# A change to a kernel

A Trainium2 kernel in raw Bass. Each change is traced through the code before it is run; then its result is given, and at the end why.

## The inputs

From the reference program:

~~~python
kernel_name = 'mk_gnn_preln_d4_gnn_r32_772ee2'
~~~

The reference program's inputs, by name, type and shape:

~~~text
x: float32 [3125, 96]
src: int32 [53125]
dst: int32 [53125]
edge_attr_4: float32 [53125, 4]
L0_gnn_W_in: float32 [96, 96]
L0_gnn_b_in: float32 [96]
L0_gnn_gcn_W: float32 [3, 96, 96]
L0_gnn_gcn_b: float32 [3, 96]
L0_gnn_W_out: float32 [96, 96]
L0_gnn_b_out: float32 [96]
L1_gnn_W_node: float32 [96, 96]
L1_gnn_b_node: float32 [96]
L1_gnn_g_node: float32 [96]
L1_gnn_beta_node: float32 [96]
L1_gnn_W_edge: float32 [4, 96]
L1_gnn_b_edge: float32 [96]
L1_gnn_g_edge: float32 [96]
L1_gnn_beta_edge: float32 [96]
L1_gnn_W_msg: float32 [288, 96]
L1_gnn_b_msg: float32 [96]
L1_gnn_g_msg: float32 [96]
L1_gnn_beta_msg: float32 [96]
L2_gnn_W: float32 [96, 96]
L2_gnn_att_src: float32 [96]
L2_gnn_att_dst: float32 [96]
L2_gnn_bias: float32 [96]
L3_gnn_Wl: float32 [96, 96]
L3_gnn_bl: float32 [96]
L3_gnn_Wr: float32 [96, 96]
L3_gnn_gamma: float32 [96]
L3_gnn_beta: float32 [96]
~~~

## The kernel

This version passes the check below. Parts that the changes do not touch are left out, as marked.

~~~python
import concourse.bass as bass
import numpy as np
from concourse import mybir
from contextlib import ExitStack
DT = mybir.dt
ALU = mybir.AluOpType
ACT = mybir.ActivationFunctionType
AX = mybir.AxisListType
N, E, D, DE = 3125, 53125, 96, 4
P = 125
B = N // P
T = E // P
W = 20
NWIN = -(-N // W)
NPAD = N + 1
U = 12
S = -(-(T + NWIN - 1) // U) * U
# ... lines 18 to 21 left out
RC, RR = 5, T // 5
ROUND = 12582912.0
G = 5
NG = B // G
STAT_GROUPS = [(i * 2000, 4, 500) for i in range(26)] + [(52000, 3, 375)]
# ... lines 27 to 29 left out
NCH = T // G
BY_PE = 5
GROUPS = (NCH - BY_PE) // 4
SHARES = ((0, 7), (7, 13), (13, 19), (19, B))
HOT_SLOTS = 14
LENT = 19
LENT_AT = {1: (0, 1, 2), 4: (3,), 6: (4,), 8: (5,)}
ZW = 340
ZERO_GROUPS = T * D // ZW // 5
EDGE_PRODUCTS = 2 * NG + 3 * (len(PB) + 1)
# ... lines 40 to 44 left out
SLOTS = 6
ESLOTS = 3
NEG_SLOPE, SOFTMAX_EPS = 0.2, 1e-16
# ... lines 48 to 53 stand in the diff
    fp32, fp16, bf16, i32, i16, u32 = DT.float32, DT.float16, DT.bfloat16, DT.int32, DT.int16, DT.uint32
    ctx = ExitStack()
    with ctx:
        def sb(name, shape, dt):
            return ctx.enter_context(nc.sbuf_tensor(name, shape, dt))
        def sem(name):
            return ctx.enter_context(nc.semaphore(name))
        def carver(region):
            at = [0]
            def take(lanes, words):
                piece = region[0:lanes, at[0]:at[0] + words]
                at[0] += words
                assert at[0] <= region.shape[1], at[0]
                return piece
# ... lines 68 to 81 stand in the diff
        SETUP = 12600
        X = sb("X", [P, B, D], fp32)
        AR = sb("arena", [128, 9125], fp32)
        ident = sb("ident", [P, P], fp32)
# ... lines 86 to 92 stand in the diff
        lnm = sb("lnm", [P, B], fp32)
        lnv = sb("lnv", [P, B], fp32)
        row_of = sb("row_of", [P, 2, B], i32)
        bn_rows = sb("bn_rows", [P, 2, D], fp32)
# ... lines 97 to 103 stand in the diff
        rows_i = take(1, 2 * T).bitcast(i32).rearrange("p (r t) -> p r t", r=2)
        cols = take(RR, 3 * RC).rearrange("p (r c) -> p r c", r=3)
        e_dst = take(RR, RC * P).bitcast(i32)
        e_src = take(RR, RC * P).bitcast(i32)
        f_q, f_r = take(RR, RC * P), take(RR, RC * P)
        sel = take(RR, RC * S // 2).bitcast(fp16).rearrange("p (c s) -> p c s", c=RC)
        sel_a = take(RR, S // 2).bitcast(fp16)
        tq = take(RR, 4 * RC * P // 2 ).bitcast(fp16).rearrange("p (q c i) -> p q c i", q=4, c=RC)
        wrow = take(P, S)
        trow = take(P, S)
        take = carver(AR)
# ... lines 115 to 117 left out
        slot_table = take(1, S // U * REGS).bitcast(i32).rearrange("p (g r) -> p g r", r=REGS)
        steps_upto = take(1, 2 * P).bitcast(i32)
# ... lines 120 to 122 left out
        run_ring = take(P, 2 * T).bitcast(i32).rearrange("p (r t) -> p r t", r=2)
        node_edge, counted = take(P, 2 * B), take(P, 2 * B)
        run_last = take(P, 1).bitcast(i32)
# ... lines 126 to 132 left out
        onehotR = [words[:, r * (B * W // 2):(r + 1) * (B * W // 2)].bitcast(fp16)
                   for words, n in ((hotsR, 8), (below_words, HOTS - 8)) for r in range(n)]
        def hot(s):
            return s % HOTS
        iota_n = X[:, :, :].rearrange("p b c -> p (b c)").bitcast(i16)[:, 0:3126]
# ... lines 138 to 144 stand in the diff
        Z = take(P, 4 * G * D).rearrange("p (s k c) -> p s k c", s=4, k=G)
        dst_last = take(P, 1).bitcast(i32)
# ... lines 147 to 150 left out
        dst_sb = QB[:, :, :, :].rearrange("p s k c -> p (s k c)")[:, 0:T].bitcast(i32)
# ... lines 152 to 154 left out
        CT_lent = CT[:, LENT:B, 0:N]
        take = carver(CT_words[:, LENT * NPAD // 2:])
        ea = take(DE + 1, 4 * G * P).rearrange("p (s w) -> p s w", s=4)
# ... lines 158 to 166 stand in the diff
        take = carver(AR)
        HS = take(P, B * (D + 1)).rearrange("p (b c) -> p b c", b=B)
# ... lines 169 to 176 left out
        cmax, dst_lin, dst_abs = (take(P, B) for _ in range(3))
        deg = sb("deg", [P, B], fp32)
        valid = sb("valid", [P, B], fp32)
        a_src, a_dst = valid[:, :], dinv[:, :]
        dst_first = sb("dst_first", [P, 1], i32)
        H = AR[0:P, 0:2400].rearrange("p (b c) -> p b c", c=D)
        SPL = AR[0:P, 2400:4800].bitcast(fp16).rearrange("p (s b c) -> p s b c", s=2, c=D)
        SPB = AR[0:P, 2400:4800].bitcast(fp16).rearrange("p (b c) -> p b c", c=2 * D)
        take = carver(AR[:, 4800:6000])
# ... lines 186 to 192 left out
        Y = AR[0:P, 2400:4800].rearrange("p (b c) -> p b c", c=D)
# ... lines 194 to 225 left out
        d_zero = [sem(f"d_zero{k}") for k in range(5)]
        zeros_set = sem("zeros_set")
        nf_stored, nf_back = sem("nf_stored"), sem("nf_back")
        sums_here = [sem(f"sums_here{g}") for g in range(NG)]
# ... lines 230 to 232 left out
        ct_done, ct_stored, ct_back = sem("ct_done"), sem("ct_stored"), sem("ct_back")
        split_p, src_loaded, src_read = sem("split_p"), sem("src_loaded"), sem("src_read")
# ... lines 235 to 242 left out
        ld_idx = sem("ld_idx")
        ld_d = [sem(f"ld_d{k}") for k in range(2)]
        st_s = [sem(f"st_s{k}") for k in range(2)]
        rows_here = [sem(f"rows_here{k}") for k in range(4)]
        pq_ready, p_stored, q_stored, q_first, d_scattered = (
            sem("pq_ready"), sem("p_stored"), sem("q_stored"), sem("q_first"), sem("d_scattered"))
        pre_psum, pre_relu, src_in, z_ready, q_step, s_step, y_done, sq_done, sq_summed, rpart_psum = (
            sem("pre_psum"), sem("pre_relu"), sem("src_in"), sem("z_ready"), sem("q_step"), sem("s_step"), sem("y_done"),
            sem("sq_done"), sem("sq_summed"), sem("rpart_psum"))
        last_idx, tails_hot, lanes_iota = sem("last_idx"), sem("tails_hot"), sem("lanes_iota")
        ld_dst, ld_last, node_part_done, layer_done = sem("ld_dst"), sem("ld_last"), sem("node_part_done"), sem("layer_done")
# ... lines 254 to 256 left out
        def chunks(eng, body):
            for c in range(5):
                body(0, c)
            with eng.Fori(0, (NCH - 9) // 4) as it:
                for c in range(5, 9):
                    body(it, c)
            for c in range(5, 9):
                body((NCH - 9) // 4, c)
        def ring(it, c, n):
            return c % n, it * (4 // n) + c // n
        def gathers_upto(it, c):
            slot, used = ring(it, c, 4)
            if isinstance(it, int) and it == 0 and c < BY_PE:
                return 16 * G * (used + 1)
            return used * (16 * (G - 1)) + 16 * (G - 1) + (32 if slot == 0 else 16)
        def share_at(it, c):
            if isinstance(it, int):
                return (0, c - 1) if it == 0 and 1 <= c < BY_PE else None
            return it + 1, c - BY_PE
        def hot_slot(q, b):
            return b - SHARES[q][0] + q % 2 * (HOT_SLOTS // 2)
        def before(it, c, end=NCH):
            return not isinstance(it, int) or 4 * it + c < end
        ld_edges, ld_rows, ld_w, ld_x, ld_p = sem("ld_edges"), sem("ld_rows"), sem("ld_w"), sem("ld_x"), sem("ld_p")
# ... lines 281 to 283 left out
        dve_chain = sem("dve_chain")
# ... lines 285 to 301 left out
        out_ready, stored = sem("out_ready"), sem("stored")
        block = ctx.enter_context(nc.Block())
        @block.sync
        def _(sp):
# ... lines 306 to 309 left out
            with nc.allow_non_contiguous_dma(reason="the last dst of each run"):
                sp.dma_start(run_last, dst_runs[:, T - 1:T]).then_inc(ld_edges, 16)
            for k in range(8):
# ... lines 313 to 321 stand in the diff
                sp.dma_start(tile, dram).then_inc(ld_e, 16)
            sp.wait_ge(zeros_set, 1)
            sp.wait_ge(attr_ones, 1)
            for i, (e0, tiles, n) in enumerate(STAT_GROUPS):
# ... lines 326 to 328 left out
                    sp.dma_start(attr[32 * t:32 * t + DE, i % 2, 0:n], edge_attr_T[:, e0 + t * n:e0 + t * n + n]).then_inc(ld_attr[i % 2], 16)
                if i in LENT_AT:
# ... lines 331 to 345 stand in the diff
            sp.dma_start(WT[D:128, 2, :], weights_T[10, 0:128 - D]).then_inc(ld_w, 16)
# ... lines 347 to 360 stand in the diff
                sp.dma_start(ea[0:DE, slot, :], edge_attr_T[:, bass.ds(i * (G * P), G * P)]).then_inc(ld_ea[slot], 16)
            def load_dst(it, c):
                slot, i = c % 2, it * 4 + c
                if isinstance(i, int) and i == 0:
                    sp.wait_ge(y_free, 1)
                    sp.wait_ge(d_scattered, 16 * B)
# ... lines 367 to 380 stand in the diff
                if before(it, c + 1):
                    load_dst(it, c + 1)
                if c == BY_PE + 2 and not isinstance(it, int):
                    load_src(it + 2)
                if c == BY_PE - 1:
                    load_src(1)
                if c >= 2:
                    store(it, c - 2)
# ... lines 389 to 397 stand in the diff
            store((NCH - 9) // 4, 8)
# ... lines 399 to 421 stand in the diff
            pool.iota(iota_n, pattern=[[1, 3126]], base=0, channel_multiplier=0).then_inc(pool_consts, 1)
            pool.iota(node_id[:, :], pattern=[[P, B]], base=0, channel_multiplier=1,
# ... lines 424 to 436 left out
            pool.memset(zeros[:, :], 0.0).then_inc(zeros_set, 1)
            pool.wait_ge(win_tables, 2)
            for q in range(2):
                for b in range(B):
# ... lines 441 to 443 left out
                    pool.indirect_dma_start(out=run_ring[:, n % 2, :], out_offset=None, in_=dst_runs,
                                            in_offset=bass.IndirectOffsetOnAxis(ap=row_of[:, q, b:b + 1].bitcast(u32), axis=0)
# ... lines 446 to 452 left out
            for g in range(NG):
                bl = slice(G * g, G * g + G)
                pool.wait_ge(means_known, g + 1)
                pool.tensor_tensor(H[:, bl, :], X[:, bl, :], lnm[:, bl].unsqueeze(2).to_broadcast([P, G, D]), ALU.add).then_inc(means_off, 1)
            pool.wait_ge(last_idx, 1)
            for k in range(5):
                pool.wait_ge(d_zero[k], 16 * ZERO_GROUPS)
            for b in range(B):
                if b % G == 0:
                    pool.wait_ge(prod_used, EDGE_PRODUCTS + b // G + 1)
# ... lines 463 to 475 stand in the diff
                reach(pool, sq_done, i - 3)
                for k in range(G if i < BY_PE else G - 1):
                    pool.indirect_dma_start(out=Z[:, slot, k, :], out_offset=None, in_=P_dram,
                                            in_offset=bass.IndirectOffsetOnAxis(ap=src_idx[:, i * G + k:i * G + k + 1].bitcast(u32), axis=0)
                                            ).then_inc(rows_here[slot], 16)
            pool.wait_ge(sq_summed, NCH)
            pool.iota(iota_f, pattern=[[1, P]], base=0, channel_multiplier=0,
                      allow_small_or_imprecise_dtypes=True).then_inc(lanes_iota, 1)
            for k in range(2):
                pool.wait_ge(st_s[k], 16 * (NCH // 2 + (k == 0)))
            pool.wait_ge(last_idx, 1)
            for b in range(B):
                pool.indirect_dma_start(out=H[:, b, :], out_offset=None, in_=S_dram,
                                        in_offset=bass.IndirectOffsetOnAxis(ap=row_of[:, 1, b:b + 1].bitcast(u32), axis=0)
                                        ).then_inc(sums_here[b // G], 16)
            pool.wait_ge(msg_scale, 1)
            for g in range(NG):
                bl = slice(G * g, G * g + G)
                pool.tensor_tensor(Y[:, bl, :], deg[:, bl].unsqueeze(2).to_broadcast([P, G, D]), bn_rows[:, 0:1, :].to_broadcast([P, G, D]),
                                   ALU.mult).then_inc(shifted, 1)
                pool.wait_ge(shifted, 2 * g + 1)
                pool.tensor_tensor(X[:, bl, :], X[:, bl, :], Y[:, bl, :], ALU.add).then_inc(shifted, 1)
# ... lines 498 to 505 left out
            for g in range(BY_DVE, NG):
                h = H[:, G * g:G * g + G, :]
                pool.tensor_tensor(h, h, bn_rows[:, 1:2, :].to_broadcast([P, G, D]), ALU.mult).then_inc(scaled_by_pool, 1)
                pool.wait_ge(scaled_by_pool, 2 * (g - BY_DVE) + 1)
                pool.tensor_tensor(h, h, bn_rows[:, 0:1, :].to_broadcast([P, G, D]), ALU.add).then_inc(scaled_by_pool, 1)
        @block.vector
        def _(dve):
            chain = [0]
            def link(ins):
                chain[0] += 1
                ins.then_inc(dve_chain, 1)
                dve.wait_ge(dve_chain, chain[0])
# ... lines 518 to 523 left out
            floor_div(r_w1[:, T - 1:T], rows_i[:, 1, T - 1:T], W)
            link(dve.tensor_tensor(r_d[:, 0:T - 1], r_w0[:, 1:T], r_w0[:, 0:T - 1], ALU.subtract))
            link(dve.tensor_tensor(r_d[:, T - 1:T], r_w1[:, T - 1:T], r_w0[:, T - 1:T], ALU.subtract))
# ... lines 527 to 530 left out
            link(dve.tensor_tensor(r_o, r_o, iota_s[0:1, 0:T], ALU.add))
            link(dve.memset(r_next, 30000.0))
            link(dve.tensor_copy(r_next[:, 0:T - 1], r_o[:, 1:T]))
# ... lines 534 to 562 left out
            for h in range(2):
                s = slice(h * HALF, (h + 1) * HALF)
# ... lines 565 to 591 left out
            for g in range(NG):
                bl = slice(G * g, G * g + G)
                dve.tensor_tensor(X[:, bl, :], X[:, bl, :], lnv[:, bl].unsqueeze(2).to_broadcast([P, G, D]), ALU.mult).then_inc(x_normed, 1)
            dve.wait_ge(runs_counted, 2 * B)
            link(dve.tensor_scalar(counted, counted, 0.5, 0.5 * T, ALU.mult, ALU.add))
            link(dve.scalar_tensor_tensor(upto_pos[:, :, :], upto_pos[:, :, :], float(T),
# ... lines 598 to 602 left out
            for own in CT_own:
                link(dve.tensor_tensor(own, own, identb[:, :].unsqueeze(1).to_broadcast([P, own.shape[1], P]), ALU.add))
            dve.engine_nop().then_inc(ct_done, 1)
            n_prod, n_chain, n_ready = [0], [0], [0]
            def over_blocks(v, nb=B):
                return v.unsqueeze(2).to_broadcast([P, nb, D])
            def over_nodes(v, nb=B):
                return v.to_broadcast([P, nb, D])
# ... lines 611 to 614 left out
            def products(use):
                for g in range(NG):
                    dve.wait_ge(prod_psum, n_prod[0] + 1)
                    use(slice(G * g, G * g + G), PO[n_prod[0] % 2][0:P, :, 0:D], g)
                    n_prod[0] += 1
                dve.wait_ge(prod_used, n_prod[0])
            def deviations(bl, nb):
                link(dve.tensor_reduce(lnm[:, bl], X[:, bl, :], AX.X, ALU.add))
                link(dve.tensor_scalar(lnm[:, bl], lnm[:, bl], -1.0 / D, None, ALU.mult))
                link(dve.tensor_tensor(H[:, bl, :], X[:, bl, :], over_blocks(lnm[:, bl], nb), ALU.add))
                link(dve.tensor_tensor(Y[:, bl, :], H[:, bl, :], H[:, bl, :], ALU.mult))
                link(dve.tensor_reduce(lnv[:, bl], Y[:, bl, :], AX.X, ALU.add))
            def layer_norm(known=False):
                if not known:
                    deviations(slice(0, B), B)
                dve.tensor_scalar(lnv[:, :], lnv[:, :], 1.0 / D, LN_EPS, ALU.mult, ALU.add).then_inc(var_ready, 1)
                rsqrt(lnv[:, :])
                for g in range(NG):
                    bl = slice(G * g, G * g + G)
                    ins = dve.scalar_tensor_tensor(H[:, bl, :], H[:, bl, :], 0.0, over_blocks(lnv[:, bl], G), ALU.max, ALU.mult)
                    ins.then_inc(h_ready, 1)
                    n_ready[0] += 1
            def blocks_of(k):
                n0, nn = PB[k]
                return slice(n0 // P, (n0 + nn) // P), nn // P
            def peaks(k):
                bl, nb = blocks_of(k)
                link(dve.tensor_reduce(row_top[:, bl], H[:, bl, :], AX.X, ALU.max))
            def scaled(k):
                bl, nb = blocks_of(k)
                link(dve.tensor_tensor(TMP[k], H[:, bl, :], over_blocks(dinv[:, bl], nb), ALU.mult))
            LATE = len(PB) - 2
            def find_scale():
# ... lines 648 to 656 left out
                link(dve.tensor_scalar(top.bitcast(i32), top.bitcast(i32), EXPONENT, None, ALU.bitwise_and))
# ... lines 658 to 660 left out
            def split(scale, scaled_first):
                reach(dve, agg_psum, len(PB) * n_split[0])
                n_split[0] += 1
                for k in range(len(PB)):
                    bl, nb = blocks_of(k)
                    v = TMP[k] if scaled_first else H[:, bl, :]
# ... lines 667 to 677 left out
            n_prod[0] += NG
# ... lines 679 to 683 left out
            dve.wait_ge(ld_p, 16 * 4)
            for l in range(3):
                find_scale()
# ... lines 687 to 693 stand in the diff
                    dve.wait_ge(prod_used, n_prod[0] + 1)
                    link(dve.tensor_tensor(TMP[k], TMP[k], over_nodes(ROWS[:, l:l + 1, :], nb), ALU.add))
                    ins = dve.scalar_tensor_tensor(H[:, bl, :], TMP[k], 0.0, H[:, bl, :], ALU.max, ALU.add)
# ... lines 697 to 710 left out
            link(dve.tensor_scalar(ecols[:, 3:5], ecols[:, 3:5], 1.0 / E, None, ALU.mult))
# ... lines 712 to 727 left out
            def deviations_summed(g):
                bl = slice(G * g, G * g + G)
                dve.wait_ge(off_squares, g + 1)
                link(dve.tensor_reduce(lnv[:, bl], Y[:, bl, :], AX.X, ALU.add))
            products(to_x)
            deviations_summed(NG - 1)
# ... lines 734 to 740 left out
            def sum_nodes(v, row):
                dve.tensor_reduce(row, v.rearrange("p b c -> p c b"), AX.X, ALU.add).then_inc(y_ready, 1)
                n_bn[0] += 1
                dve.wait_ge(bn_sum, n_bn[0])
            def batch_norm(v, square, gamma, beta, use):
# ... lines 746 to 754 left out
                for g in range(NG):
                    bl = slice(G * g, G * g + G)
# ... lines 757 to 766 left out
            link(dve.tensor_scalar(lnm[:, :], upto_pos[:, 0, :], 1.0, 0.0, ALU.subtract, ALU.max))
            dve.tensor_copy(row_of[:, 1, :], lnm[:, :]).then_inc(last_idx, 1)
# ... lines 769 to 777 stand in the diff
            link(dve.tensor_scalar(lnm[:, :], lnm[:, :], -float(T), None, ALU.mult))
            link(dve.tensor_tensor(lnm[:, :], lnm[:, :], upto_pos[:, 0, :], ALU.add))
# ... lines 780 to 782 left out
            products(copy_to(Y))
            dve.engine_nop().then_inc(pq_ready, 1)
            link(dve.tensor_reduce(top, Y.rearrange("p b c -> p (b c)"), AX.X, ALU.max, apply_absolute_value=True))
# ... lines 786 to 791 left out
            link(dve.tensor_scalar(top.bitcast(i32), top.bitcast(i32), EXPONENT, None, ALU.bitwise_and))
            link(dve.tensor_scalar(p_scales[:, 1:2], top, 2.0 ** -14, None, ALU.mult))
            link(dve.reciprocal(p_scales[:, 0:1], p_scales[:, 1:2]))
            link(dve.tensor_scalar(PH[:, 0, :, :], Y, p_scales[:, 0:1], None, ALU.mult))
# ... lines 796 to 802 stand in the diff
                    dve.wait_ge(src_loaded, g * 16 + 16)
                    reach(dve, src_hots, g * B)
                    if isinstance(g, int):
                        dve.wait_ge(d_scattered, 16 * B)
                    dve.tensor_copy(src_16, src_32).then_inc(src_read, 1)
# ... lines 808 to 812 left out
            def step_q(it, c, k):
                slot, i = c % 2, it * 4 + c
# ... lines 815 to 817 left out
                prev = QB[:, slot, k - 1, :] if k else QB[:, 1 - slot, G - 1, :]
                dve.wait_ge(q_step, i * G + k)
                dve.scalar_tensor_tensor(QB[:, slot, k, :], prev, same[:, bass.ds(i * G + k, 1)], Dr[:, slot, k, :],
                                         ALU.mult, ALU.add).then_inc(q_step, 1)
            def step_s(it, c, k):
                (slot, used), i, y = ring(it, c, 2), it * 4 + c, Z[:, c % 4, k, :]
                if k == 0:
                    dve.wait_ge(y_done, i + 1)
                    reach(dve, st_s[slot], used * 16)
                if isinstance(i, int) and i + k == 0:
                    dve.tensor_copy(SO[:, 0, 0, :], y).then_inc(s_step, 1)
                    return
                prev = SO[:, slot, k - 1, :] if k else SO[:, 1 - slot, G - 1, :]
                dve.wait_ge(s_step, i * G + k)
                dve.scalar_tensor_tensor(SO[:, slot, k, :], prev, same[:, bass.ds(i * G + k, 1)], y,
                                         ALU.mult, ALU.add).then_inc(s_step, 1)
            def edge_step(it, c):
                (slot, used), i, z = ring(it, c, 4), it * 4 + c, Z[:, c % 4, :, :]
# ... lines 836 to 839 left out
                if isinstance(i, int) and i < BY_PE:
                    dve.wait_ge(rows_here[slot], gathers_upto(it, c))
                    dve.tensor_tensor(z, psR[c % 2], z, ALU.add).then_inc(src_in, 1)
                else:
                    dve.tensor_copy(z[:, G - 1, :], psR[c % 2][:, G - 1, :]).then_inc(last_rows, 1)
                    dve.wait_ge(rows_here[slot], gathers_upto(it, c))
                    dve.tensor_tensor(z[:, 0:G - 1, :], psR[c % 2][:, 0:G - 1, :], z[:, 0:G - 1, :], ALU.add).then_inc(src_in, 1)
                    dve.wait_ge(last_rows, i - (BY_PE - 1))
                dve.wait_ge(ld_d[c % 2], ring(it, c, 2)[1] * 16 + 16)
# ... lines 849 to 856 left out
            for k in range(G):
                step_s((NCH - 9) // 4, 8, k)
            mean, scale = bn_rows[:, 0, :], bn_rows[:, 1, :]
            dve.wait_ge(s_step, T)
            dve.wait_ge(sq_summed, NCH)
# ... lines 862 to 867 left out
            dve.wait_ge(st_s[1], 16 * (NCH // 2))
            for b in range(B):
                dve.tensor_scalar(tail_hot[b], iota_f, lnv[:, b:b + 1], None, ALU.is_equal).then_inc(tails_hot, 1)
            def tails(bl, ps, g):
# ... lines 872 to 878 stand in the diff
            link(dve.tensor_scalar(sq_row, sq_row, 1.0 / E, None, ALU.mult))
            for g in range(NG):
                dve.wait_ge(sums_here[g], 16 * G)
                for b in range(G * g, G * g + G):
                    dve.scalar_tensor_tensor(H[:, b, :], H[:, b, :], valid[:, b:b + 1], TAILS[:, b, :], ALU.mult, ALU.add
                                             ).then_inc(block_sums, 1)
            dve.wait_ge(node_sum, 1)
            link(dve.tensor_scalar(mean, PS[0:P, 0:D], 1.0 / E, None, ALU.mult))
# ... lines 887 to 890 left out
            link(dve.tensor_tensor(scale, scale, ROWS[:, 2, :], ALU.mult))
            link(dve.tensor_tensor(msq, mean, scale, ALU.mult))
            dve.tensor_tensor(mean, ROWS[:, 3, :], msq, ALU.subtract).then_inc(msg_scale, 1)
            dve.engine_nop().then_inc(layer_done, 1)
            dve.wait_ge(block_sums, B)
            for g in range(NG):
                bl = slice(G * g, G * g + G)
                link(dve.tensor_tensor(H[:, bl, :], H[:, bl, :], over_nodes(bn_rows[:, 1:2, :], G), ALU.mult))
            def squares_summed(g):
                bl = slice(G * g, G * g + G)
                dve.wait_ge(x_dev_sq, g + 1)
                link(dve.tensor_reduce(lnv[:, bl], Y[:, bl, :], AX.X, ALU.add))
            for g in range(NG):
                bl = slice(G * g, G * g + G)
                dve.wait_ge(shifted, 2 * g + 2)
                link(dve.tensor_tensor(X[:, bl, :], X[:, bl, :], H[:, bl, :], ALU.add))
                link(dve.tensor_reduce(lnm[:, bl], X[:, bl, :], AX.X, ALU.add))
                link(dve.tensor_scalar(lnm[:, bl], lnm[:, bl], -1.0 / D, None, ALU.mult))
                dve.tensor_tensor(H[:, bl, :], X[:, bl, :], over_blocks(lnm[:, bl], G), ALU.add).then_inc(x_dev, 1)
                if g:
                    squares_summed(g - 1)
            squares_summed(NG - 1)
            dve.wait_ge(x_dev, NG)
            layer_norm(known=True)
            dve.wait_ge(ld_p, 16 * 12)
            dve.wait_ge(ld_w, 240)
            link(dve.tensor_copy(W3[:, 0:D], WT[0:D, 0, :]))
            for k in range(2):
                link(dve.tensor_tensor(sq_row[0:D, :], WT[0:D, 0, :], ROWS[0:D, k, :], ALU.mult))
# ... lines 920 to 943 left out
            def greatest(j):
                k, i = STEPS[j]
                n0, nn = DST[k]
# ... lines 947 to 953 stand in the diff
                if i == B - 1:
                    reach(dve, acc_T, k)
                dve.scalar_tensor_tensor(acc[:, 0:nn] if i == B - 1 else side[:, 0:nn], counts, key, side[:, 0:nn],
                                         ALU.min, ALU.max).then_inc(max_step, 1)
            def dst_terms(k):
                n0, nn = DST[k]
                nc_, bl = nn // P, slice(n0 // P, (n0 + nn) // P)
# ... lines 961 to 968 left out
            def weights(j):
# ... lines 970 to 972 left out
                dve.scalar_tensor_tensor(att[:, j % SLOTS, 0:nn], EXPS[j % ESLOTS][:, 0:nn], WEIGHT_BOUND, CT[:, i, n0:n0 + nn],
                                         ALU.min, ALU.mult).then_inc(w_done, 1)
            def normalized(k):
# ... lines 976 to 981 left out
                dve.tensor_tensor(OX[:, 0:nc_, :], OX[:, 0:nc_, :], over_nodes(ROWS[:, 2:3, :], nc_), ALU.add).then_inc(ox_ready, 1)
            def add_attention(k):
                n0, nn = DST[k]
                bl = slice(n0 // P, (n0 + nn) // P)
# ... lines 986 to 1004 left out
            for own in CT_own:
                link(dve.tensor_tensor(own, own, identb[:, :].unsqueeze(1).to_broadcast([P, own.shape[1], P]), ALU.subtract))
# ... lines 1007 to 1009 left out
            for k in range(len(PB)):
                bl, nb = blocks_of(k)
                link(dve.tensor_scalar(SPB[:, bl, 0:D], H[:, bl, :], LN_SCALE, None, ALU.mult))
                dve.scalar_tensor_tensor(SPB[:, bl, D:2 * D], H[:, bl, :], LN_SCALE, SPB[:, bl, 0:D], ALU.mult, ALU.subtract
# ... lines 1014 to 1016 left out
            def own_part(bl, ps, g):
                dve.tensor_tensor(H[:, bl, :], ps, over_nodes(ROWS[:, 3:4, :], G), ALU.add).then_inc(prod_used, 1)
            products(own_part)
            square_row = DEV_SUMS[:, 0, 0:1, :]
            shift_row, mean_row, var_row = ROWS[:, 2:3, :], bn_rows[:, 0:1, :], bn_rows[:, 1:2, :]
            def mean_part(k, bl, nb, ps):
                dve.tensor_tensor(TMP[k], ps, over_blocks(lnm[:, bl], nb), ALU.mult).then_inc(prod_used, 1)
                dve.wait_ge(prod_used, n_prod[0] + 1)
                link(dve.tensor_tensor(H[:, bl, :], TMP[k], H[:, bl, :], ALU.add))
                if k == 0:
                    dve.tensor_reduce(bn_rows[:, 0, :], H[:, bl, :].rearrange("p b c -> p c b"), AX.X, ALU.add).then_inc(range_sum, 1)
# ... lines 1028 to 1030 left out
                link(dve.tensor_tensor(TMP[k], H[:, bl, :], over_nodes(shift_row, nb), ALU.subtract))
# ... lines 1032 to 1038 left out
            dve.wait_ge(ld_p, 16 * 14)
# ... lines 1040 to 1047 left out
            link(dve.tensor_tensor(var_row, var_row, ROWS[:, 0:1, :], ALU.mult))
            link(dve.tensor_tensor(mean_row, mean_row, var_row, ALU.mult))
            dve.tensor_tensor(mean_row, ROWS[:, 1:2, :], mean_row, ALU.subtract).then_inc(scale_ready, 1)
            dve.wait_ge(scale_ready, 1)
            for g in range(NG):
# ... lines 1053 to 1058 left out
                dve.scalar_tensor_tensor(X[:, bl, :], H[:, bl, :], 0.0, X[:, bl, :], ALU.max, ALU.add).then_inc(out_ready, 1)
        @block.tensor
        def _(pe):
# ... lines 1062 to 1094 left out
            for g in range(S // U):
                _, regs = nc.values_load_multi_w_load_instructions(
# ... lines 1097 to 1133 left out
            def feature_matmuls(i):
                _, tiles, n = STAT_GROUPS[i]
# ... lines 1136 to 1250 left out
            def pre(it, c):
                (slot, used), i = ring(it, c, 4), it * 4 + c
                pe.wait_ge(ld_ea[slot], used * 16 + 16)
# ... lines 1254 to 1294 left out
            pe.wait_ge(s_step, T)
# ... lines 1296 to 1371 left out
        def _(act):
# ... lines 1373 to 1377 left out
            def transposes():
                if n_prod[0]:
                    act.wait_ge(prod_psum, n_prod[0])
                for g in range(NG):
# ... lines 1382 to 1385 left out
            def ones_row():
                act.activation(TB[D:D + 1, :], ones[D:D + 1, 0:1].to_broadcast([1, N]), ACT.Copy).then_inc(tb_ones, 1)
            def feature_sums(i):
                _, tiles, n = STAT_GROUPS[i]
# ... lines 1390 to 1411 left out
            def clear(k):
                act.activation(slots[k], ones[0:P, 0:1].to_broadcast([P, B * W]), ACT.Copy, scale=0.0).then_inc(slot_free, 1)
# ... lines 1414 to 1431 left out
            for w in range(NWIN):
                if w % 8 == 0:
                    n = min(8, NWIN - 1 - w)
                    _, upto = nc.values_load_multi_w_load_instructions(
# ... lines 1436 to 1443 left out
                act.activation(CT[:, :, w * W:w * W + n], slots[w % BANKS].rearrange("p (b w) -> p b w", b=B)[:, :, 0:n], ACT.Copy
# ... lines 1445 to 1448 left out
                if n_rows < 2 * B and w >= ROWS_FROM and (w % 3 == 2 or w >= ROWS_DENSE and w % 3 == 0):
                    count_row(n_rows)
# ... lines 1451 to 1457 stand in the diff
                    act.activation(lnv[:, :], lnv[:, :], ACT.Sqrt).then_inc(x_std, 1)
                elif w >= 99 and 2 * (w // 3 - 33) + w % 3 < B:
# ... lines 1460 to 1463 left out
            for g in range(NG):
                act.wait_ge(prod_psum, n_prod[0] + 1)
                act.activation(H[:, G * g:G * g + G, :], PO[n_prod[0] % 2][0:P, :, 0:D], ACT.Relu).then_inc(prod_used, 1)
# ... lines 1467 to 1473 left out
            n_prod[0] += NG
            for g in range(NG):
                act.wait_ge(means_off, g + 1)
                act.activation(Y[:, G * g:G * g + G, :], H[:, G * g:G * g + G, :], ACT.Square).then_inc(off_squares, 1)
# ... lines 1478 to 1484 stand in the diff
                act.activation(NF[:, G * g:G * g + G, :], PO[n_prod[0] % 2][0:P, :, 0:D], ACT.Relu).then_inc(prod_used, 1)
                n_prod[0] += 1
# ... lines 1487 to 1510 left out
            for g in range(NG):
                act.wait_ge(x_dev, g + 1)
                act.wait_ge(shifted, 2 * g + 2)
                act.activation(Y[:, G * g:G * g + G, :], H[:, G * g:G * g + G, :], ACT.Square).then_inc(x_dev_sq, 1)
            n_prod[0] += NG
            root(lnv[:, :])
            transposes()
            n_prod[0] += NG
            def rows_to_sbuf(k):
                nn = DST[k][1]
                reach(act, att_added, B * (k - 1))
                for n, (r, row) in enumerate(((1, abs_row), (0, lin_row))):
                    act.wait_ge(row_psum, 2 * k + n + 1)
                    act.activation(dst_rows[:, k % 2, r, 0:nn], row[:, 0:nn], ACT.Copy).then_inc(row_sbuf, 1)
# ... lines 1525 to 1566 left out
            for k, (n0, nn) in enumerate(PB):
                act.wait_ge(agg_psum, n_agg[0] + 1)
                reach(act, prod_psum, n_prod[0] + NG + k - 1)
# ... lines 1570 to 1573 left out
def layout(i):
    def c(a):
        return np.ascontiguousarray(a)
    zeros = np.zeros(D, np.float32)
    gcn = "L0_gnn_gcn_"
    weights = [i["L0_gnn_W_in"].T, *(i[gcn + "W"][k].T for k in range(3)), i["L0_gnn_W_out"].T, i["L1_gnn_W_node"],
# ... lines 1580 to 1584 left out
    return dict(x=c(i["x"]), dst_tiles=c(i["dst"].reshape(T, P)), src_tiles=c(i["src"].reshape(T, P)),
                dst_lanes=c(i["dst"].reshape(T, P).T), dst_runs=c(i["dst"].reshape(P, T)),
                src_runs=c(i["src"].reshape(P, T)),
                src_last_steps=c(i["src"].reshape(P, T).T[G - 1::G].reshape(1, NCH * P)[:, np.r_[0:NCH * P, 0:4 * P]]),
# ... lines 1589 to 1602 left out
~~~

## The check

Each version is built for the chip and then run in the instruction-level simulator with its race detector on. The run must end, and the outputs must be finite and agree with the reference within bounds. A version can fail by a data race, a semaphore race, a deadlock, NaN or inf, wrong values, a read of memory that it has not written, or a refusal by the build. The simulator fills memory that was never written with NaN and refuses most reads of bytes that still belong to an earlier tile.

## Change 1, to the kernel above

~~~diff
--- before.py
+++ after.py
@@ -48,6 +48,8 @@
 EXPONENT = 0x7F800000
 LN_SCALE = 4096.0
 BY_DVE = 3
+LANES = (slice(0, 120), slice(120, 125))
+FULL = 128
 ROWS_FROM, ROWS_DENSE = 14, 137
 def build_program(nc, x, dst_tiles, src_tiles, dst_lanes, dst_runs, src_runs, src_last_steps, edge_attr_T, weights_T,
                   weights_msg_edge, edge_W, edge_cols, bias_rows, out):
@@ -68,14 +70,15 @@
             return take
         P_dram = nc.dram_tensor("src_part", [N, D], fp32).ap()
         Q_dram = nc.dram_tensor("dst_part", [N, D], fp32).ap()
-        F_dram = nc.dram_tensor("dst_part_at_first_edge", [E, D], fp32).ap()
-        S_dram = nc.dram_tensor("running_sums", [E, D], fp32).ap()
+        F_dram = nc.dram_tensor("dst_part_at_first_edge", [FULL * T, D], fp32).ap()
+        S_dram = nc.dram_tensor("running_sums", [FULL * T, D], fp32).ap()
         NF_dram = nc.dram_tensor("node_part", [N, D], fp32).ap()
         CT_dram = nc.dram_tensor("lent_counts", [P, B - LENT, N], fp16).ap()
-        F_runs = F_dram.rearrange("(p j) c -> p j c", p=P)
-        S_runs = S_dram.rearrange("(p j) c -> p j c", p=P)
-        CT = sb("counts_T", [P, B, NPAD], fp16)
-        CT_words = CT[:, :, :].rearrange("p b n -> p (b n)").bitcast(fp32)
+        F_runs = F_dram.rearrange("(p j) c -> p j c", p=FULL)
+        S_runs = S_dram.rearrange("(p j) c -> p j c", p=FULL)
+        CT_all = sb("counts_T", [FULL, B, NPAD], fp16)
+        CT = CT_all[0:P, :, :]
+        CT_words = CT_all[:, :, :].rearrange("p b n -> p (b n)").bitcast(fp32)
         NWORDS = B * NPAD // 2
         CT_own = [CT[:, :, :].rearrange("p b n -> p (b n)")[:, 0:(B - 1) * (NPAD + P)].rearrange("p (b w) -> p b w", b=B - 1)[:, :, 0:P],
                   CT[:, B - 1:B, (B - 1) * P:B * P]]
@@ -86,7 +89,8 @@
         identb = sb("identb", [P, P], bf16)
         ones = sb("ones", [P, P], fp32)
         WT = sb("weights", [128, 8, D], fp32)
-        ROWS = sb("node_row_params", [P, 4, D], fp32)
+        ROWS_all = sb("node_row_params", [FULL, 4, D], fp32)
+        ROWS = ROWS_all[0:P, :, :]
         node_id = sb("node_id", [P, B], fp32)
         upto_pos = sb("edges_upto", [P, 2, B], fp32)
         dinv = sb("dinv", [P, B], fp32)
@@ -97,7 +101,7 @@
         W3 = sb("W3", [D, D + 2], fp32)
         eW = sb("eW", [96 + DE + 1, D], fp32)
         ecols = sb("ecols", [D, 6], fp32)
-        zeros = sb("zeros", [P, ZW], fp32)
+        zeros = sb("zeros", [FULL, ZW], fp32)
         esum = sb("esum", [D, 2, len(STAT_GROUPS)], fp32)
         take = carver(CT_words[:, NWORDS - SETUP:NWORDS])
         rows = take(1, 8 * T).rearrange("p (r t) -> p r t", r=8)
@@ -138,7 +142,8 @@
         take = carver(AR)
         take(P, 4 * G * P)
         squares = take(P, G * P)
-        SO, Dr = (take(P, 2 * G * D).rearrange("p (s k c) -> p s k c", s=2, k=G) for _ in range(2))
+        SO_all, Dr_all = (take(FULL, 2 * G * D).rearrange("p (s k c) -> p s k c", s=2, k=G) for _ in range(2))
+        SO, Dr = SO_all[0:P], Dr_all[0:P]
         same = take(P, T)
         QB = take(P, 2 * G * D).rearrange("p (s k c) -> p s k c", s=2, k=G)
         take(P, 4 * G)
@@ -158,9 +163,10 @@
         RE = take(D, 2 * G * P).rearrange("p (s w) -> p s w", s=2)
         PH = take(P, B * D).bitcast(fp16).rearrange("p (s b c) -> p s b c", s=2, c=D)
         src_idx = take(P, T).bitcast(i32)
-        NF = CT_words[:, NWORDS - B * D:].rearrange("p (b c) -> p b c", c=D)
+        NF = CT_words[0:P, NWORDS - B * D:].rearrange("p (b c) -> p b c", c=D)
         by_pe = take(D, 500)
-        src_32 = take(P, 500).bitcast(i32)
+        src_32_all = take(FULL, 500).bitcast(i32)
+        src_32 = src_32_all[0:P, :]
         src_16 = take(P, 250).bitcast(i16)
         src_hot = [w.bitcast(fp16) for w in [AR[0:P, 250 * r:250 * r + 250] for r in range(HOT_SLOTS - 4)] + [take(P, 250) for _ in range(4)]]
         p_scales = sb("p_scales", [P, 2], fp32)
@@ -313,9 +319,10 @@
                 sp.dma_start(WT[0:D, k, :], weights_T[k]).then_inc(ld_w, 16)
             sp.dma_start(WT[D:D + 1, :, :], bias_rows[0:8].rearrange("(o k) c -> o k c", o=1)).then_inc(ld_w, 16)
             sp.wait_ge(runs_below_sum, 1)
-            sp.dma_start(X[:, :, :], x.rearrange("(b p) c -> p b c", p=P)).then_inc(ld_x, 16)
+            for lanes in LANES:
+                sp.dma_start(X[lanes, :, :], x.rearrange("(b p) c -> p b c", p=P)[lanes]).then_inc(ld_x, 16)
             for k, row in enumerate((11, 12, 13, 4)):
-                sp.dma_start(ROWS[:, k, :], bias_rows[row:row + 1, :].to_broadcast([P, D])).then_inc(ld_p, 16)
+                sp.dma_start(ROWS_all[:, k, :], bias_rows[row:row + 1, :].to_broadcast([FULL, D])).then_inc(ld_p, 16)
             for t in range(4):
                 sp.dma_start(eW[32 * t:32 * t + DE + 1, :], edge_W).then_inc(ld_e, 16)
             for dram, tile in ((edge_cols, ecols[:, 0:2]), (weights_msg_edge, W3[:, 0:D])):
@@ -331,15 +338,17 @@
                     if i == 1:
                         sp.wait_ge(ct_done, 1)
                     for b in LENT_AT[i]:
-                        sp.dma_start(CT_dram[:, b, :], CT_lent[:, b, :]).then_inc(ct_stored, 16)
+                        for lanes in LANES:
+                            sp.dma_start(CT_dram[lanes, b, :], CT_lent[lanes, b, :]).then_inc(ct_stored, 16)
                 if i == 3:
                     sp.wait_ge(hT_psum, NG)
-                    sp.dma_start(X[:, :, :], x.rearrange("(b p) c -> p b c", p=P)).then_inc(ld_x, 16)
+                    for lanes in LANES:
+                        sp.dma_start(X[lanes, :, :], x.rearrange("(b p) c -> p b c", p=P)[lanes]).then_inc(ld_x, 16)
                 if 0 <= i - 2 < ZERO_GROUPS:
                     for t in range(5):
                         reach(sp, d_zero[t], 16 * (i - 2))
                         w0 = (5 * (i - 2) + t) * ZW
-                        sp.dma_start(F_dram.rearrange("(p j) c -> p (j c)", p=P)[:, w0:w0 + ZW], zeros[:, :]).then_inc(d_zero[t], 16)
+                        sp.dma_start(F_dram.rearrange("(p j) c -> p (j c)", p=FULL)[:, w0:w0 + ZW], zeros[:, :]).then_inc(d_zero[t], 16)
             sp.wait_ge(layer_done, 1)
             for k in range(3):
                 sp.dma_start(WT[0:D, k, :], weights_T[8 + k]).then_inc(ld_w, 16)
@@ -347,14 +356,18 @@
             for lanes in (W_low[0:64, :], W_low[64:128, :]):
                 sp.dma_start(lanes, weights_T[10, 128 - D:D]).then_inc(ld_w, 16)
             for k in range(4):
-                sp.dma_start(ROWS[:, k, :], bias_rows[14 + k:15 + k, :].to_broadcast([P, D])).then_inc(ld_p, 16)
-            sp.dma_start(dst_sb, dst_runs).then_inc(ld_dst, 16)
+                sp.dma_start(ROWS_all[:, k, :], bias_rows[14 + k:15 + k, :].to_broadcast([FULL, D])).then_inc(ld_p, 16)
+            for lanes in LANES:
+                sp.dma_start(dst_sb[lanes], dst_runs[lanes]).then_inc(ld_dst, 16)
             sp.wait_ge(pq_ready, 1)
-            sp.dma_start(Q_dram.rearrange("(b p) c -> p b c", p=P), H).then_inc(q_stored, 16)
+            for lanes in LANES:
+                sp.dma_start(Q_dram.rearrange("(b p) c -> p b c", p=P)[lanes], H[lanes]).then_inc(q_stored, 16)
             sp.wait_ge(pq_ready, 2)
-            sp.dma_start(P_dram.rearrange("(b p) c -> p b c", p=P), Y).then_inc(p_stored, 16)
+            for lanes in LANES:
+                sp.dma_start(P_dram.rearrange("(b p) c -> p b c", p=P)[lanes], Y[lanes]).then_inc(p_stored, 16)
             sp.wait_ge(ea_ones, 1)
-            sp.dma_start(src_idx, src_runs).then_inc(ld_idx, 16)
+            for lanes in LANES:
+                sp.dma_start(src_idx[lanes], src_runs[lanes]).then_inc(ld_idx, 16)
             def load_attr(it, c):
                 (slot, used), i = ring(it, c, 4), it * 4 + c
                 reach(sp, pre_psum, i - 3)
@@ -367,14 +380,14 @@
                     with nc.allow_non_contiguous_dma(reason="the last dst of each run"):
                         sp.dma_start(dst_last, dst_runs[:, T - 1:T]).then_inc(ld_last, 16)
                 reach(sp, z_ready, i - 1)
-                sp.dma_start(Dr[:, slot, :, :], F_runs[:, bass.ds(i * G, G), :]).then_inc(ld_d[slot], 16)
+                sp.dma_start(Dr_all[:, slot, :, :], F_runs[:, bass.ds(i * G, G), :]).then_inc(ld_d[slot], 16)
             def store(it, c):
                 i = it * 4 + c
                 sp.wait_ge(s_step, i * G + G)
-                sp.dma_start(S_runs[:, bass.ds(i * G, G), :], SO[:, c % 2, :, :]).then_inc(st_s[c % 2], 16)
+                sp.dma_start(S_runs[:, bass.ds(i * G, G), :], SO_all[:, c % 2, :, :]).then_inc(st_s[c % 2], 16)
             def load_src(g):
                 reach(sp, src_read, g)
-                sp.dma_start(src_32, src_last_steps[:, bass.ds(g * (4 * P) + BY_PE * P, 4 * P)].to_broadcast([P, 4 * P])).then_inc(src_loaded, 16)
+                sp.dma_start(src_32_all, src_last_steps[:, bass.ds(g * (4 * P) + BY_PE * P, 4 * P)].to_broadcast([FULL, 4 * P])).then_inc(src_loaded, 16)
             def traffic(it, c):
                 if before(it, c + 3):
                     load_attr(it, c + 3)
@@ -389,9 +402,10 @@
             for c in range(3):
                 load_attr(0, c)
             sp.wait_ge(prod_used, EDGE_PRODUCTS + 3 * NG + 1)
-            sp.dma_start(NF_dram.rearrange("(b p) c -> p b c", p=P), NF).then_inc(nf_stored, 16)
+            for lanes in LANES:
+                sp.dma_start(NF_dram.rearrange("(b p) c -> p b c", p=P)[lanes], NF[lanes]).then_inc(nf_stored, 16)
             load_dst(0, 0)
-            sp.wait_ge(nf_stored, 16)
+            sp.wait_ge(nf_stored, 32)
             load_src(0)
             chunks(sp, traffic)
             store((NCH - 9) // 4, 7)
@@ -399,23 +413,27 @@
             sp.wait_ge(src_loaded, 16 * (GROUPS + 1))
             sp.wait_ge(src_hots_used, GROUPS * B)
             sp.wait_ge(rpart_psum, NCH)
-            sp.dma_start(NF, NF_dram.rearrange("(b p) c -> p b c", p=P)).then_inc(nf_back, 16)
+            for lanes in LANES:
+                sp.dma_start(NF[lanes], NF_dram.rearrange("(b p) c -> p b c", p=P)[lanes]).then_inc(nf_back, 16)
             sp.wait_ge(node_part_done, 1)
             for b in range(2):
-                sp.dma_start(CT_lent[:, b, :], CT_dram[:, b, :]).then_inc(ct_back, 16)
+                for lanes in LANES:
+                    sp.dma_start(CT_lent[lanes, b, :], CT_dram[lanes, b, :]).then_inc(ct_back, 16)
             sp.wait_ge(layer_done, 2)
             for k, row in enumerate((18, 19, 20, 9)):
-                sp.dma_start(ROWS[:, k, :], bias_rows[row:row + 1, :].to_broadcast([P, D])).then_inc(ld_p, 16)
+                sp.dma_start(ROWS_all[:, k, :], bias_rows[row:row + 1, :].to_broadcast([FULL, D])).then_inc(ld_p, 16)
             for b in range(2, B - LENT):
-                sp.dma_start(CT_lent[:, b, :], CT_dram[:, b, :]).then_inc(ct_back, 16)
+                for lanes in LANES:
+                    sp.dma_start(CT_lent[lanes, b, :], CT_dram[lanes, b, :]).then_inc(ct_back, 16)
             sp.wait_ge(layer_done, 3)
             for k in range(2):
-                sp.dma_start(ROWS[:, k, :], bias_rows[21 + k:22 + k, :].to_broadcast([P, D])).then_inc(ld_p, 16)
+                sp.dma_start(ROWS_all[:, k, :], bias_rows[21 + k:22 + k, :].to_broadcast([FULL, D])).then_inc(ld_p, 16)
             for g in range(NG):
                 sp.wait_ge(out_ready, g + 1)
-                sp.dma_start(out.rearrange("(b p) c -> p b c", p=P)[:, G * g:G * g + G, :], X[:, G * g:G * g + G, :]
-                             ).then_inc(stored, 16)
-            sp.wait_ge(stored, 16 * NG)
+                for lanes in LANES:
+                    sp.dma_start(out.rearrange("(b p) c -> p b c", p=P)[lanes, G * g:G * g + G, :], X[lanes, G * g:G * g + G, :]
+                                 ).then_inc(stored, 16)
+            sp.wait_ge(stored, 32 * NG)
         @block.gpsimd
         def _(pool):
             pool.iota(iota_s, pattern=[[1, S]], base=0, channel_multiplier=0).then_inc(pool_consts, 1)
@@ -463,13 +481,13 @@
                 pool.indirect_dma_start(out=F_dram, out_offset=bass.IndirectOffsetOnAxis(ap=row_of[:, 0, b:b + 1].bitcast(u32), axis=0),
                                         in_=H[:, b, :], in_offset=None, bounds_check=E - 1, oob_is_err=False
                                         ).then_inc(d_scattered, 16)
-            pool.wait_ge(q_stored, 16)
+            pool.wait_ge(q_stored, 32)
             pool.wait_ge(q_step, 1)
             pool.indirect_dma_start(out=QB[:, 0, 0, :], out_offset=None, in_=Q_dram,
                                     in_offset=bass.IndirectOffsetOnAxis(ap=dst_first[:, :].bitcast(u32), axis=0)).then_inc(q_first, 16)
-            pool.wait_ge(p_stored, 16)
+            pool.wait_ge(p_stored, 32)
             pool.wait_ge(prod_psum, EDGE_PRODUCTS + 3 * NG + 1)
-            pool.wait_ge(ld_idx, 16)
+            pool.wait_ge(ld_idx, 32)
             for i in range(NCH):
                 slot = i % 4
                 reach(pool, s_step, (i - 3) * G)
@@ -687,7 +705,7 @@
                 split(half_scale, True)
                 link(dve.tensor_scalar(dinv_unscaled, dinv[:, :], unscale, None, ALU.mult))
                 if l == 1:
-                    dve.wait_ge(ld_x, 32)
+                    dve.wait_ge(ld_x, 64)
                     link(dve.tensor_tensor(X[:, :, :], X[:, :, :], over_nodes(ROWS[:, 3:4, :]), ALU.add))
                 def conv(k, bl, nb, ps):
                     dve.tensor_tensor(TMP[k], ps, over_blocks(dinv_unscaled[:, bl], nb), ALU.mult).then_inc(prod_used, 1)
@@ -769,9 +787,10 @@
             dve.wait_ge(last_idx, 1)
             products(copy_to(H))
             dve.engine_nop().then_inc(pq_ready, 1)
-            dve.wait_ge(ct_stored, 16 * (B - LENT))
+            dve.wait_ge(ct_stored, 32 * (B - LENT))
             dve.memset(ea, 1.0).then_inc(ea_ones, 1)
-            dve.wait_ge(ld_dst, 16)
+            link(dve.memset(SO_all[96:FULL], 0.0))
+            dve.wait_ge(ld_dst, 32)
             link(dve.tensor_copy(dst_first[:, :], dst_sb[:, 0:1]))
             dve.tensor_tensor(same[:, 1:T], dst_sb[:, 1:T], dst_sb[:, 0:T - 1], ALU.is_equal).then_inc(q_step, 1)
             floor_div(lnm[:, :], upto_pos[:, 0, :], T)
@@ -796,7 +815,7 @@
             link(dve.scalar_tensor_tensor(PH[:, 1, :, :], Y, p_scales[:, 0:1], PH[:, 0, :, :], ALU.mult, ALU.subtract))
             dve.engine_nop().then_inc(split_p, 1)
             n_prod[0] += NG
-            dve.wait_ge(p_stored, 16)
+            dve.wait_ge(p_stored, 32)
             dve.engine_nop().then_inc(y_free, 1)
             def hots_of(g, q):
                 if q == 0:
@@ -872,7 +891,7 @@
                 dve.tensor_copy(TAILS[:, bl, :], ps).then_inc(prod_used, 1)
             products(tails)
             dve.wait_ge(ld_p, 16 * 8)
-            dve.wait_ge(nf_back, 16)
+            dve.wait_ge(nf_back, 32)
             batch_norm(NF, Y, ROWS[:, 0:1, :], ROWS[:, 1:2, :],
                        use=lambda bl: link(dve.tensor_tensor(X[:, bl, :], X[:, bl, :], NF[:, bl, :], ALU.add)))
             dve.engine_nop().then_inc(node_part_done, 1)
@@ -947,7 +966,7 @@
                 counts, key = CT[:, i, n0:n0 + nn], a_src_key[:, i:i + 1]
                 reach(dve, max_step, j)
                 if j == LENT:
-                    dve.wait_ge(ct_back, 16 * (B - LENT))
+                    dve.wait_ge(ct_back, 32 * (B - LENT))
                 if i == 0:
                     dve.tensor_scalar(side[:, 0:nn], counts, key, None, ALU.min).then_inc(max_step, 1)
                     return
@@ -1451,7 +1470,7 @@
                     n_rows += 1
                 elif w < 3 * B and w % 3 < 2:
                     if w == 0:
-                        act.wait_ge(ld_x, 16)
+                        act.wait_ge(ld_x, 32)
                     moment_of_x(w // 3, w % 3)
                 elif w == 97:
                     act.wait_ge(x_var, 1)
@@ -1478,7 +1497,7 @@
             root(lnv[:, :])
             transposes()
             n_prod[0] += 2 * NG + 1
-            act.wait_ge(ct_stored, 16 * (B - LENT))
+            act.wait_ge(ct_stored, 32 * (B - LENT))
             for g in range(NG):
                 act.wait_ge(prod_psum, n_prod[0] + 1)
                 act.wait_ge(prod_used, n_prod[0])
~~~

### Trace

1. The diff, hunk by hunk.
- Constants `LANES` (0:120, 120:125) and `FULL = 128`.
- DRAM `F_dram` and `S_dram` grow to 128·425 rows, and `F_runs` and `S_runs` are viewed with p=128. `CT_all` has 128 lanes, `CT` is its first 125, and `CT_words` now spans 128 lanes.
- `ROWS_all` (128) with `ROWS` as a view; `zeros` has 128 lanes.
- `SO_all` and `Dr_all` are carved at 128 lanes from the arena. `NF` gets `[0:P]`. `src_32_all` is 128 lanes.
- The X load is split by lanes (`ld_x` twice); ROWS loads are 128 wide (`ld_p`).
- `CT_dram` stores are split (`ct_stored`); the second X load is split; zeroing is 128 wide (`d_zero`).
- Splits on `ld_dst`, `q_stored`, `p_stored`, `ld_idx`.
- `Dr_all` load, `SO_all` store, `src_32_all` load.
- Splits on `nf_stored`, `nf_back`, `ct_back`, `stored`, with waits doubled.
- Pool, DVE and ACT waits doubled. One new DVE `memset(SO_all[96:FULL], 0.0)`.

2. DRAM numbering. Does p=128 move any real row? T = 53125/125 = 425. The old view put row p·425+j at lane p. The new one divides 54400 rows by 128, again 425, so lane p still starts at p·425. Rows 53125 to 54399 are lanes 125 to 127. The scatter keeps `bounds_check=E - 1`, so rows past 53124 are still dropped. The final gather uses `row_of[:, 1, b:b+1]`, the same indices as before. Numbering is unchanged.

3. Zeroing. One lane holds 425·96 = 40800 words, and 40800/340 = 120 pieces, so `ZERO_GROUPS` = 24. With i = 2, t = 0, w0 is 0; with i = 25, t = 4, w0 = 119·340 = 40460, ending at 40800. `STAT_GROUPS` has 27 entries, so i = 25 occurs. The source is `zeros[:, :]` on 128 lanes, filled by `pool.memset(zeros[:, :], 0.0)` over the whole tile, and `sp.wait_ge(zeros_set, 1)` precedes the loop. Rows for lanes 125 to 127 are therefore written before any `Dr_all` load. Pool waits for each `d_zero[k]` at 384 before scattering, and `load_dst` waits for `d_scattered` at 400.

4. Store of `SO_all`. `sp.dma_start(S_runs[...], SO_all[:, c % 2, :, :])` reads lanes 125 to 127. Who writes them? `step_s` writes `SO`, lanes 0 to 124 only. The new memset covers lanes 96 to 127, both slots. It begins on a quadrant boundary and spans 32 lanes of SBUF, fp32. DVE runs it under `link`, long before the first `s_step`; SP waits `s_step` at 5 before store 0, so the order reaches SP.

5. Does the memset hit live data in lanes 96 to 124? Arena words: 4·5·125 = 2500, squares to 3125, `SO` 3125 to 4085, `Dr` to 5045, `same` to 5470, `QB` to 6430. `H` is words 0 to 2400, so the Q store and the Pool scatter reading `H` are clear of it. `dst_sb` lies in QB, from 5470, and its DMA may be in flight: clear too. `Y` is 2400 to 4800 and does overlap. What reads Y at that moment? The ACT squares went into Y and DVE consumed them after `off_squares`. The same words serve as `SPL`, read by the PE aggregations, which precede the `products(copy_to(H))` results DVE has waited for through `prod_psum`. The next contents of Y come from `products(copy_to(Y))`, after the memset on DVE and after its link wait. The P store starts only at `pq_ready` 2. The overlap is ordered.

6. Do lanes 125 to 127 of `SO_all` stay zero? Y's products write `[P]` lanes only, and Z, squares and QB are `take(P, ...)`. They stay defined. `Dr_all` lanes 125 to 127 are written by DMA and never read, since `Dr` is `Dr_all[0:P]`. Its reuse is held by `reach(sp, z_ready, i - 1)` together with the `ld_d` wait in `edge_step`. The 128-lane DMA carries one semaphore, so its extra lanes follow the same order. The first one follows `y_free`, and `y_free` follows `p_stored` 32.

7. `src_32_all`: the DMA to 128 lanes is held by `reach(sp, src_read, g)`. DVE waits `src_loaded` at 16g+16 before copying, so each rewrite follows the full landing of the previous one. Its words also belong to the lent part of CT and possibly to `NF`; those hold lanes below 125 only, and load 0 still waits for the NF store.

8. X load counts. First load: 16+16 = 32, and ACT waits 32 at w = 0. Second: total 64, DVE waits 64 at l == 1. Could a second-load increment satisfy the 32? It is issued only after `hT_psum` reaches NG, whose data chain passes through ACT's moments, `x_std` and `x_normed`, all after the 32 wait. The Trainium skill's DMA page warns about two DMAs sharing a semaphore and a partial count. Here every wait is the full total of what has been issued, so the warning does not bite.

9. Lent counts. `LENT_AT` gives 3+1+1+1 = 6 blocks, two DMAs each: 12·16 = 192 = 32·6. Both waiters, DVE and ACT, use 32·(B − LENT). Returning: 2 blocks then 4, also 192, and `greatest` waits 192 at j == LENT. The first two blocks are still issued after `node_part_done`, the rest after `layer_done` 2.

10. Remaining totals: `q_stored` 32 and Pool waits 32; `p_stored` 32 with Pool and DVE at 32; `ld_dst` 32 with DVE 32; `ld_idx` 32 with Pool 32; `nf_stored` 32 with SP 32; `nf_back` 32 with DVE 32; `stored` 2·5·16 = 160 = 32·NG. None is left short or unreachable among the printed lines. Left-out waits on these names cannot be checked.

11. ROWS. `ld_p` still gains 64, 128, 192, 224, matching waits at 16·4, 16·8, 16·12, 16·14. Lanes 125 to 127 are rewritten by later batches, each behind `layer_done`, which follows DVE's wait for the previous batch. No write-write race.

12. Shapes. `CT = CT_all[0:P, :, :]` has the same row step; `CT_own` and `CT_lent` derive from it, 125 lanes. `CT_words` is 128 lanes, and carved pieces cut `region[0:lanes]`. `NF` is cut to `[0:P]`, so `H`-shaped partners still match. Could another unsliced use of `CT_words` stand in a left-out line? Not visible. `X[lanes, :, :]` and the DRAM side `[lanes]` are both [120, 25, 96] or [5, 25, 96]; `dst_sb[lanes]` and `dst_runs[lanes]` are [120, 425] and [5, 425]. The two slices are disjoint and cover 125. DMA has no start-lane restriction that 120 would break; on the Trainium skill's SBUF page a partition merely picks a port.

13. Space. The SBUF tensors gain lanes, not bytes per lane: 25·3126·2 = 156300 bytes for CT is unchanged, and `zeros` and ROWS likewise. The carved word counts are also unchanged, so the carver assert holds.

14. Weighing. The riskiest new access is the DMA read of `SO_all` lanes 125 to 127. `link(dve.memset(SO_all[96:FULL], 0.0))` closes it, and its overlap with Y is closed by DVE order before `products(copy_to(Y))`. All printed semaphore totals double consistently. The residual risk is in left-out users of `CT_words` or of the doubled semaphores. The forecast is a pass.

Verdict before the run: it passes the check (chance of passing: 88 in 100).

### Result

The version failed with a data race.

~~~text
RaceCondition: Single-core race (core 0)
WRITE(arena) without proper synchronization with prior op READ(arena) that updates st_s0 to 688, but this WRITE only waited on st_s0 >= 672. The prior op is SDMA packets on HWDGE queue of SP (qSPDynamicHW) engines 0,1,2,3,4,5,6,7,8,9,10,11,12,13,14,15 (#563 on engine 0).
Prior Instruction I-670 :  SP DMACopy wait:S[s_step]>=425 out=[dt.float32@running_sums_set+40320:[[40800, 128], [1, 480]]] in=[dt.float32@arena_set+3125:[[9125, 128], [1, 480]]] queue=qSPDynamicHW mode=Copy oob_is_err=True cce_op=AluOpType.bypass single_packet=False ant_dge_precooked=True  update:S[st_s0]+=16
Current Instruction I-5914 : DVE TensorTensor wait:S[dve_chain]>=230 out=[dt.float32@arena_set+2400:[[9125, 125], [1, 2400]]] in=[dt.float32@counts_T_set+36675:[[39075, 125], [1, 2400]], dt.float32@counts_T_set+36675:[[39075, 125], [1, 2400]]] op=AluOpType.mult  update:S[dve_chain]++1
~~~

## Trying a fix

The read is the last store, chunk 84: NCH = 85, so slot 0 has 43 stores and `st_s0` ends at 688. The write is `batch_norm` putting the squares of `NF` into `Y`, words 2400 to 4800, over `SO` slot 0 at 3125. DVE knows only 42·16 = 672, from `step_s`; its later wait is on `st_s[1]`. Formerly store and `nf_back` load both had 125 lanes, hence five engines: the load's writes followed the store's reads in each ring. Now `SO_all[:, c % 2, :, :]` with 128 lanes uses 16 engines, while the loads of 120 and 5 lanes use 15 and 5, so engine 15 is uncovered. DVE must wait for 688, best beside its `st_s[1]` wait. The Q store stays covered: the P store repeats its split.

~~~diff
--- before.py
+++ after.py
@@ -885,4 +885,5 @@
             link(dve.tensor_scalar(lnv[:, :], node_id[:, :], node_id[:, 0:1], None, ALU.subtract))
             link(dve.tensor_scalar(lnv[:, :], lnv[:, :], lnm[:, 0:1], -1.0, ALU.subtract, ALU.mult))
+            dve.wait_ge(st_s[0], 16 * (NCH // 2 + 1))
             dve.wait_ge(st_s[1], 16 * (NCH // 2))
             for b in range(B):
~~~

DVE waits for all 43 stores of slot 0 before it reuses those words, whichever engines carry them. The count 688 is the one Pool already waits for. No deadlock follows: SP issues store 84 once `s_step` reaches 425, which DVE has passed by then. No space changes. The remaining risk is another order that rested on equal engine sets, in left-out lines or later in the run; the printed ones have full waits or matching splits. Chance of passing: 87 in 100.

The patched version passed the check.

The run confirms that a DVE wait for 688 closes the reported race; the patched version was not run on a chip. It cures the fault and keeps every 128-lane access. It gives up the overlap of chunk 84's store with the DVE `tail_hot` writes and the tail products. SP could instead wait for that count before issuing the `nf_back` loads, whose completion DVE already awaits.

## Why change 1 failed

The deciding rule is the order within one queue of one DMA engine: a later packet's write comes after an earlier packet's read, and nothing is ordered across engines. By the Trainium skill's DMA page, the engine count k is the largest number up to 16 that divides the slowest dims of size above 1 on both sides. Before the change, among the printed waits only the full count of `nf_back` kept the write of the squares behind the last store's reads; the body of `batch_norm` is left out, and the message shows that write.

A chip could be harmed: by that page's swizzle engine 15 carries real lanes such as 92 to 95, and late reads would store squares as running sums.

The trace in hindsight. Step 10 went wrong. It closed "`nf_back` 32 with DVE 32" as a matching total and never asked what else that wait protected. Step 5 saw that `Y` overlaps `SO`, but tested only the new memset, not the later `batch_norm(NF, Y, ...)` against the last `SO_all` store. Step 14 repeated that limited test, and was wrong to place the residual risk only in left-out lines and to forecast a pass.

Step 8 used the skill's DMA page only for shared-semaphore counts. The same page states how k follows from the slowest dim, and that a narrower DMA's full count says nothing about a wider DMA's other engines.

Before the run it could be seen that nothing else among the printed waits filled the gap. DVE had the full count of `st_s[1]` only, and the full count of `st_s[0]` was awaited by Pool alone. `lanes_iota` is raised before that Pool wait, and `sums_here` is awaited by DVE only after this `batch_norm`.

To carry over. When a change alters the lane counts of HWDGE DMAs, recompute k for each. For every buffer that an earlier DMA reads and whose reuse relied on the semaphore of a later DMA on the same queue, check that the later DMA still writes on every engine of the earlier one, or that the earlier DMA's own full count is awaited, directly or through another engine. Where the earlier DMA writes the buffer and the later DMA itself reads or overwrites it, ring order does not help, and the earlier one's completion must be awaited before the later one is issued.
